# A change to a kernel

A Trainium2 kernel in raw Bass for eight cores. Each change is traced through the code before it is run; then its result is given, and at the end why.

## The inputs

From the reference program:

~~~python
kernel_name = 'mk_prb_d1_jaxref_4096_321ca8'
def setup_inputs(seed: int = 0):
    np.random.seed(seed)
    _w = jnp.asarray
    def _L0_attn_setup():
        import jax, jax.numpy as jnp
        import numpy as np
        H = 4096
        NH = 32
        QR = 1536
        KVR = 512
        RD = 64
        ND = 128
        VD = 128
        QK = RD + ND
        EPS = 1e-06
        THETA = 10000.0
        B, S = (2, 1024)
        def rmsnorm(x, w):
            norm = jnp.sqrt(jnp.sum(x * x, axis=-1, keepdims=True)) * x.shape[-1] ** (-0.5)
            return x / (norm + EPS) * w
        def rope_cos_sin(seq_len):
            inv_freq = 1.0 / THETA ** (jnp.arange(0, RD, 2, dtype=jnp.float32) / RD)
            t = jnp.arange(seq_len, dtype=jnp.float32)
            freqs = jnp.outer(t, inv_freq)
            emb = jnp.concatenate([freqs, freqs], -1)
            return (jnp.cos(emb), jnpp_cos_sin_dummy() if False else jnp.sin(emb))
        def rotate_half(x):
            x1, x2 = jnp.split(x, 2, axis=-1)
            return jnp.concatenate([-x2, x1], axis=-1)
        key = jax.random.key(seed)
        ks = jax.random.split(key, 8)
        sc = 0.02
        return {'hidden_states': jax.random.normal(ks[0], (B, S, H), jnp.float32), 'w_qa': jax.random.normal(ks[1], (H, QR), jnp.float32) * sc, 'g_qa': jnp.ones((QR,), jnp.float32), 'w_qb': jax.random.normal(ks[2], (QR, NH * QK), jnp.float32) * sc, 'w_kva': jax.random.normal(ks[3], (H, KVR + RD), jnp.float32) * sc, 'g_kva': jnp.ones((KVR,), jnp.float32), 'w_kvb': jax.random.normal(ks[4], (KVR, NH * (ND + VD)), jnp.float32) * sc, 'w_o': jax.random.normal(ks[5], (NH * VD, H), jnp.float32) * sc}
    _L0_attn_in = _L0_attn_setup()
    def _L0_ffn_setup():
        import jax, jax.numpy as jnp
        import numpy as np
        OUT, IN, RANK = (4096, 4096, 1024)
        B, T = (4, 4096)
        key = jax.random.key(seed)
        kx, ku, ks, kv = jax.random.split(key, 4)
        x = jax.random.normal(kx, (B, T, IN), dtype=jnp.float32)
        U = jax.random.normal(ku, (OUT, RANK), dtype=jnp.float32) / np.sqrt(OUT)
        S = jax.random.uniform(ks, (RANK,), dtype=jnp.float32, minval=0.1, maxval=10.0)
        S = jnp.sort(S)[::-1]
        V = jax.random.normal(kv, (IN, RANK), dtype=jnp.float32) / np.sqrt(IN)
        return {'x': x, 'U': U, 'S': S, 'V': V}
    _L0_ffn_in = _L0_ffn_setup()
    _d = {
        "L0_attn_hidden_states": _L0_attn_in["hidden_states"],
        "L0_attn_w_qa": _L0_attn_in["w_qa"],
        "L0_attn_g_qa": _L0_attn_in["g_qa"],
        "L0_attn_w_qb": _L0_attn_in["w_qb"],
        "L0_attn_w_kva": _L0_attn_in["w_kva"],
        "L0_attn_g_kva": _L0_attn_in["g_kva"],
        "L0_attn_w_kvb": _L0_attn_in["w_kvb"],
        "L0_attn_w_o": _L0_attn_in["w_o"],
        "L0_ffn_U": _L0_ffn_in["U"],
        "L0_ffn_S": _L0_ffn_in["S"],
        "L0_ffn_V": _L0_ffn_in["V"],
    }
    _x0 = _d["L0_attn_hidden_states"]
    _d["L0_attn_hidden_states"] = jax.random.normal(jax.random.fold_in(jax.random.key(seed), 1), (2, 4096, 4096), dtype=_x0.dtype)
    del _x0
    return _d
~~~

## The kernel

This version passes the check below. Parts that the changes do not touch are left out, as marked.

~~~python
import math
import numpy as np
from contextlib import ExitStack
import concourse.bass as bass
import concourse.mybir as mybir
from concourse.bass_utils import run_bass_kernel_spmd
F32 = mybir.dt.float32
BF16 = mybir.dt.bfloat16
AF = mybir.ActivationFunctionType
ALU = mybir.AluOpType
AX = mybir.AxisListType
D, QR, KVR, NH, RANK = 4096, 1536, 512, 32, 1024
TO, TB = 1024, 4096
RD, ND, VD = 64, 128, 128
DC, QRC, KVC, RC = D // 128, QR // 128, KVR // 128, RANK // 128
TSB, TSO, NQC, KS, NJ = TB // 128, TO // 128, TO // 512, TB // 128, D // 512
KVW, HW, KW = KVR + RD, ND + RD, ND + VD
# ... lines 18 to 45 stand in the diff
    cosq = din("cosq", (128, TO))
    sinq = din("sinq", (128, TO))
    out = nc.dram_tensor("out", [TO, D], F32, kind="ExternalOutput").ap()
    oT_st = nc.dram_tensor("oT_st", [NH, 128, TO], BF16, kind="Internal").ap()
    with ExitStack() as top:
        E = top.enter_context
        def sem(name):
            return E(nc.semaphore(name))
        def at(name, shape, dt, kb):
            return nc.alloc_sbuf_tensor_at(name, shape, dt, offset=16512 + int(kb * 1024))
# ... lines 56 to 59 left out
        ones_f32 = at("ones_f32", [128, 128], F32, 1.25)
        ident_f32 = at("ident_f32", [128, 128], F32, 1.75)
        const_vals = [EPS_LN, 0.0]
# ... lines 63 to 70 stand in the diff
        cosQ = at("cosQ", [128, TO], BF16, 34.53125)
        sinQ = at("sinQ", [128, TO], BF16, 36.53125)
        ropeP = at("ropeP", [128, TB // 2], BF16, 38.53125)
        q_cnT = at("q_cnT", [128, QRC * TO], BF16, 46.53125)
# ... lines 75 to 82 stand in the diff
        u = at("u", [128, KVP], F32, 82.8125)
        kvn_bf = [at(f"kvn_bf{j}", [128, KVR + 128], BF16, 85.125 + 1.25 * j) for j in range(2)]
        stat = at("stat", [128, 32], F32, 87.625)
# ... lines 86 to 97 stand in the diff
        knopeT = [at("knopeT0", [128, TB], BF16, 154.53125), at("knopeT1", [128, TB], BF16, 90.53125)]
        V1h = [at("V1h0", [128, TB], BF16, 162.53125), at("V1h1", [128, TB], BF16, 98.53125)]
        PT = [at(f"PT{i}", [128, 1024], BF16, 106.53125 + 2 * i) for i in range(4)]
        qnopeT = [at(f"qnopeT{i}", [128, TO], BF16, 114.53125 + 2 * i) for i in range(2)]
        qropeM = [at(f"qropeM{i}", [128, TO], BF16, 118.53125 + 2 * i) for i in range(2)]
        qr = at("qr", [128, TO], BF16, 122.53125)
# ... lines 104 to 119 left out
        oTq = at("oTq", [128, 12 * TO], BF16, 46.53125)
        oTk = at("oTk", [128, 16 * TO], BF16, 2.53125)
        oTc = at("oTc", [128, 2 * TO], BF16, 34.53125)
        wo_buf = [at("wo0", [128, NH * 512], BF16, 154.53125), at("wo1", [128, NH * 512], BF16, 90.53125)]
        uT = [at("uT0", [128, RC * 512], BF16, 186.53125), at("uT1", [128, RC * 512], BF16, 122.53125)]
        xres = [at(f"xres{i}", [128, 512], F32, 130.53125 + 2 * i) for i in range(2)]
# ... lines 126 to 138 stand in the diff
        s_sx, v_sx, v_sa = sem("s_sx"), sem("v_sx"), sem("v_sa")
        v_ssu, s_t1, v_d, v_rd, v_s, v_kvn = (sem(n) for n in ("v_ssu", "s_t1", "v_d", "v_rd", "v_s", "v_kvn"))
        v_krs, v_ro, v_kro, v_dg = sem("v_krs"), sem("v_ro"), sem("v_kro"), sem("v_dg")
        t_kcn, t_krp, s_kct, s_krp, v_cen = sem("t_kcn"), sem("t_krp"), sem("s_kct"), sem("s_krp"), sem("v_cen")
        v_km, v_kda, t_kr2, v_kr2 = sem("v_km"), sem("v_kda"), sem("t_kr2"), sem("v_kr2")
        d_wcol = [sem(f"d_wcol{i}") for i in range(4)]
        d_cq = sem("d_cq")
        t_q, s_sq, v_raw, t_ssq = sem("t_q"), sem("s_sq"), sem("v_raw"), sem("t_ssq")
        s_rt, v_ra, v_re, v_ri, v_rB = sem("s_rt"), sem("v_ra"), sem("v_re"), sem("v_ri"), sem("v_rB")
        t_h, v_h = sem("t_h"), sem("v_h")
        d_wqn = [sem(f"d_wqn{i}") for i in range(2)]
        d_wqr = [sem(f"d_wqr{i}") for i in range(2)]
        d_wkv = [sem(f"d_wkv{i}") for i in range(2)]
        t_k, s_k, s_ksq, t_ks = sem("t_k"), sem("s_k"), sem("s_ksq"), sem("t_ks")
        v_kx, v_kd, t_kb, v_kg = sem("v_kx"), sem("v_kd"), sem("t_kb"), sem("v_kg")
        t_qn, v_qn, v_qsn = sem("t_qn"), sem("v_qn"), sem("v_qsn")
        t_qr, v_qr, v_qsr, v_qc = sem("t_qr"), sem("v_qr"), sem("v_qsr"), sem("v_qc")
        t_pm, v_pm, v_rot = sem("t_pm"), sem("v_pm"), sem("v_rot")
        d_qra, d_qrb = sem("d_qra"), sem("d_qrb")
        t_qq, v_row = sem("t_qq"), sem("v_row")
        v_kk, v_qx, v_qd = sem("v_kk"), sem("v_qx"), sem("v_qd")
        t_v, s_v = sem("t_v"), sem("s_v")
        t_s, s_exp, t_av, v_add = sem("t_s"), sem("s_exp"), sem("t_av"), sem("v_add")
        v_ls, t_l, s_ln, s_rl, v_o = sem("v_ls"), sem("t_l"), sem("s_ln"), sem("s_rl"), sem("v_o")
        d_os = [sem(f"d_os{i}") for i in range(2)]
        d_ot = [sem(f"d_ot{i}") for i in range(8)]
        d_wo = [sem(f"d_wo{i}") for i in range(2)]
        d_wo0 = [sem(f"d_wo0_{i}") for i in range(4)]
        d_u = [sem(f"d_u{i}") for i in range(2)]
        d_xr = [sem(f"d_xr{i}") for i in range(2)]
        d_out = [sem(f"d_out{i}") for i in range(2)]
        t_out, v_out = sem("t_out"), sem("v_out")
        NST = 32
        def adds_done(g):
# ... lines 173 to 190 stand in the diff
            e.wait_ge(d_os[1], 16 * (n // 2))
        def store(e, n):
            j, tc, pb = n // TSO, n % TSO, n % 2
            e.wait_ge(v_out, n + 1)
# ... lines 195 to 206 stand in the diff
                    e.wait_ge(t_s, h * NST)
                    for r in (0, RD):
                        e.dma_start(out=qropeM[1][r:r + RD, :], in_=qrot[RD:2 * RD, :]).then_inc(d_qrb, 16)
                if h == 0:
                    for r in (0, RD):
                        e.dma_start(out=qropeM[1][r:r + RD, :], in_=qrot[RD:2 * RD, :]).then_inc(d_qrb, 16)
# ... lines 213 to 215 left out
                if t < NH and t % 2 == 0:
# ... lines 217 to 219 left out
                    for r in (0, RD):
                        e.dma_start(out=qropeM[0][r:r + RD, :], in_=qrot[0:RD, :]).then_inc(d_qra, 16)
# ... lines 222 to 247 left out
            store(e, NJ * TSO - 1)
            for pb in range(2):
# ... lines 250 to 275 stand in the diff
                            in_=w_kvb[:, t * KW:(t + 1) * KW].rearrange("(c p) m -> p c m", p=128)
                            ).then_inc(d_wkv[wb], 16)
                e.dma_start(out=wqn[wb][:].rearrange("p (c m) -> p c m", c=QRC),
                            in_=w_qb[:, t * HW:t * HW + ND].rearrange("(c p) m -> p c m", p=128)
                            ).then_inc(d_wqn[wb], 16)
            def rotary_weights(k):
                for v in range(2):
                    e.dma_start(out=wqr[k % 2][:].rearrange("p (c m) -> p c m", c=QRC)[:, :, v * 64:v * 64 + 64],
# ... lines 284 to 298 stand in the diff
                    e.wait_ge(t_ssq, NQU)
                    e.dma_start(out=cosQ[:], in_=cosq[:, :]).then_inc(d_cq, 16)
# ... lines 301 to 307 stand in the diff
                if t % 2 == 0:
                    k = t // 2
# ... lines 310 to 318 left out
            for j in range(1, NJ):
# ... lines 320 to 323 left out
                else:
                    e.wait_ge(t_out, (j - 1) * TSO)
                e.dma_start(out=wo_buf[wb][:], in_=w_o[j, :, :]).then_inc(d_wo[wb], 16)
                e.dma_start(out=uT[wb][:], in_=uT_in[j, :, :]).then_inc(d_u[wb], 16)
        def vector_program(e):
            e.memset(ones_bf[:], 1.0).then_inc(v_const, 1)
            e.memset(ones_f32[:], 1.0).then_inc(v_const, 1)
            e.memset(w_kva_bf[:].rearrange("p (c m) -> p c m", c=DC)[:, :, KVW:KVP], 1.0).then_inc(v_const, 1)
            for i, val in enumerate(const_vals):
                e.memset(const_sb[:, i:i + 1], val).then_inc(v_const, 1)
            e.memset(kvn_bf[0][:, KVW:], 0.0).then_inc(v_const, 1)
            e.memset(kvn_bf[1][:, KVR:KVW], 0.0).then_inc(v_const, 1)
            e.wait_ge(v_const, NCONST)
            def chain(it):
                S = 16 * (it % 2)
# ... lines 339 to 357 stand in the diff
                e.scalar_tensor_tensor(nv, nm, nm, sa, ALU.mult, ALU.subtract).then_inc(v_nv, 1)
                e.scalar_tensor_tensor(u[:].rearrange("p (b n) -> p b n", b=2),
                                       cwB[:].rearrange("p (b n) -> p b n", b=2), nm,
                                       kv[:].rearrange("p (b n) -> p b n", b=2)[:, :, 0:KVH],
                                       ALU.mult, ALU.add).then_inc(v_u, 1)
                e.wait_ge(v_u, it + 1)
                e.scalar_tensor_tensor(junk[:], u[:, 0:KVR], 1.0, u[:, 0:KVR], ALU.mult, ALU.mult,
                                       accum_out=ssu).then_inc(v_ssu, 1)
# ... lines 366 to 379 stand in the diff
                                       ).then_inc(v_ro, 1)
                e.wait_ge(s_t1, it + 1)
                e.tensor_scalar(d, t1, r, EPS_RMS, ALU.mult, ALU.add).then_inc(v_d, 1)
# ... lines 383 to 385 left out
                if it >= 2:
                    e.wait_ge(t_krp, it - 1)
                kr = kvn_bf[it % 2][:, KVR + RD * (it % 2):KVW + RD * (it % 2)]
                e.tensor_tensor(kr, ropa[:], ropb[:], ALU.add).then_inc(v_kro, 1)
                e.wait_ge(v_rd, it + 1)
# ... lines 391 to 444 stand in the diff
                    e.reduce_max(grow[:, 8:9], krp_ps[:, 128:256], axis=AX.X).then_inc(v_kr2, 1)
            e.wait_ge(v_kr2, 1)
            def rms(hf):
                c = slice(hf * 512, hf * 512 + 512)
                dev = mrB[:, TO + hf * 512:TO + hf * 512 + 512]
                e.wait_ge(s_rt, hf + 1)
                e.tensor_tensor(rstdB[:, c], rstdB[:, c], dev, ALU.mult).then_inc(v_ra, 1)
                e.wait_ge(v_ra, hf + 1)
                e.tensor_scalar(rstdB[:, c], rstdB[:, c], EPS_RMS, None, ALU.add).then_inc(v_re, 1)
                e.wait_ge(v_re, hf + 1)
                e.reciprocal(rstdB[:, c], rstdB[:, c]).then_inc(v_ri, 1)
                e.wait_ge(v_ri, hf + 1)
                e.tensor_tensor(rstdB[:, c], rstdB[:, c], dev, ALU.mult).then_inc(v_rB, 1)
            for n in range(RC * NQC):
                rc, hf = n // NQC, n % NQC
                e.wait_ge(t_h, n + 1)
                e.scalar_tensor_tensor(h1sT[:, rc * TO + hf * 512:rc * TO + hf * 512 + 512], qu_ps[n % 2][:],
                                       SvT[:, rc:rc + 1], mrB[:, TO + hf * 512:TO + hf * 512 + 512],
                                       ALU.mult, ALU.mult).then_inc(v_h, 1)
# ... lines 464 to 466 left out
            def row_sum(g):
                p, a = g % 16, acc[g // 16 % 2]
                e.wait_ge(s_exp, g + 1)
                if p == 1:
                    if g >= 32:
                        e.wait_ge(v_ls, g // 16 - 1)
                    e.tensor_tensor(a[:], PT[(g - 1) % 4][:], PT[g % 4][:], ALU.add).then_inc(v_add, 1)
                elif p > 1:
                    e.wait_ge(v_add, adds_done(g) - 1)
                    e.tensor_tensor(a[:], a[:], PT[g % 4][:], ALU.add).then_inc(v_add, 1)
                if p == 15:
# ... lines 478 to 481 left out
                    e.tensor_tensor(lsum[:], a[:, 0:512], a[:, 512:1024], ALU.add).then_inc(v_ls, 1)
# ... lines 483 to 490 left out
            for h in range(-1, NH):
                t = h + 1
                for i in range(NST):
# ... lines 494 to 497 left out
                    if t < NH:
# ... lines 499 to 519 left out
                        if i == 13 + 6 * (t % 2):
# ... lines 521 to 523 left out
                            e.tensor_tensor(qsqn[:], qnopeT[t % 2][:], qnopeT[t % 2][:], ALU.mult).then_inc(v_qsn, 1)
                        if t % 2 == 0:
                            if i == 18:
# ... lines 527 to 529 left out
                                e.tensor_tensor(qsqr[:], qr[:], qr[:], ALU.mult).then_inc(v_qsr, 1)
                            if i == 17:
# ... lines 532 to 534 left out
                                e.tensor_tensor(qcos[:], qr[:], cosQ[:], ALU.mult).then_inc(v_qc, 1)
                            if i == 22 or i == 24:
# ... lines 537 to 539 left out
                                e.tensor_tensor(qsin[:, c], av_ps[0][:], sinQ[:, c], ALU.mult).then_inc(v_pm, 1)
                            if i == 25:
# ... lines 542 to 546 left out
                                e.tensor_tensor(qrot[:], qcos[:], qsin[:], ALU.add).then_inc(v_rot, 1)
                        if i == 26:
                            e.wait_ge(t_qq, t + 1)
                            e.reduce_max(kmax[:, 1:2], av_ps[0][:, 0:8], axis=AX.X).then_inc(v_qx, 1)
# ... lines 551 to 553 left out
                        if i == 29:
                            e.wait_ge(t_kb, t + 1)
                            e.reduce_max(grow[:, 10:12], av_ps[0][:, 0:256].rearrange("p (a n) -> p a n", a=2),
                                         axis=AX.X).then_inc(v_kg, 1)
                            e.wait_ge(v_kg, t + 1)
                            e.tensor_tensor(grow[:, 12:13], grow[:, 10:11], grow[:, 11:12], ALU.add).then_inc(v_kk, 1)
                            e.wait_ge(v_kk, t + 1)
                            e.tensor_scalar(grow[:, t % 2:t % 2 + 1], grow[:, 12:13], grow[:, 8:9], -0.5 * SCALE,
                                            ALU.add, ALU.mult).then_inc(v_row, 1)
# ... lines 563 to 566 left out
            for n in range(NJ * TSO):
# ... lines 568 to 571 left out
                    e.wait_ge(d_out[pb], 16 * (n // 2))
                e.tensor_tensor(stage[pb][:], out_ps[n % 4], xres[pb][:], ALU.add).then_inc(v_out, 1)
# ... lines 574 to 603 stand in the diff
                    keys_out(it - 2)
                e.wait_ge(v_nv, it + 1)
                e.activation(stat[:, S + 3:S + 4], stat[:, S + 2:S + 3], AF.Sqrt, scale=-1.0, bias=EPS_LN
                             ).then_inc(s_sd, 1)
# ... lines 608 to 622 stand in the diff
                e.activation(rstdB[:, c], ssq_ps[:, c], AF.Sqrt, scale=1.0 / QR).then_inc(s_rt, 1)
            def log_sums(f):
# ... lines 625 to 627 left out
                e.activation(lnl[:], f_ps[f % 2 == 0][:], AF.Ln).then_inc(s_ln, 1)
# ... lines 629 to 633 left out
            for h in range(-1, NH):
                t = h + 1
                for i in range(NST):
                    if i == 0 and 0 <= h:
                        e.wait_ge(t_v, h * 8 + 8)
                        e.activation(V1h[h % 2][:, 7 * 512:], f_ps[1][:], AF.Identity).then_inc(s_v, 1)
# ... lines 640 to 669 left out
                    if h >= 0:
# ... lines 671 to 677 left out
                        e.activation(PT[g % 4][:], s_ps[g % 2][:], AF.Exp, scale=SCALE,
                                     bias=grow[:, h % 2:h % 2 + 1]).then_inc(s_exp, 1)
            log_sums(2 * NH - 1)
            recip(2 * NH - 1)
# ... lines 682 to 698 stand in the diff
                k = kvn_bf[it % 2]
                e.wait_ge(v_kvn, it + 1)
# ... lines 701 to 707 stand in the diff
                i.then_inc(t_kcn, 1)
                if it >= 1:
# ... lines 710 to 750 stand in the diff
                qrc, hf = QUNITS[n]
                e.wait_ge(s_sq, n + 1)
                e.matmul(ssq_ps[:, hf * 512:hf * 512 + 512], ones_bf[:], qsq[n % 2][:], start=(qrc == 0),
# ... lines 754 to 772 stand in the diff
                    e.wait_ge(s_krp, TSB)
                    e.matmul(krp_ps[:, 128:256], ones_bf[:], kd_a[:], start=True, stop=True,
                             skip_group_check=True).then_inc(t_kr2, 1)
            for n in range(RC * NQC):
                rc, hf = n // NQC, n % NQC
                i = QRC + rc
# ... lines 779 to 783 left out
                unit(NQU + n, wcol[i % 4], hf).then_inc(t_h, 1)
                if n == 0:
                    squares(NQU - 1)
            e.wait_ge(v_u, TSB)
            e.wait_ge(s_kct, TSB)
            e.wait_ge(v_kr2, 1)
            e.wait_ge(s_rt, NQC)
# ... lines 791 to 834 left out
            for h in range(-1, NH):
                t = h + 1
                w = t % 2
                for i in range(NST):
                    if h >= 0 and i % 2 == 0:
                        scores(h * NST + i)
                    if t < NH:
# ... lines 842 to 887 left out
                        else:
# ... lines 889 to 898 left out
                            for slot in (2 * half, 2 * half + 1):
                                ts = n * 4 + slot
                                for c in range(KVC):
                                    m = e.matmul(f_ps[n % 2][:, slot * 128:(slot + 1) * 128],
# ... lines 903 to 905 left out
                                                 skip_group_check=True)
# ... lines 907 to 918 left out
                        if t % 2 == 0 and (i == 21 or i == 23):
# ... lines 920 to 925 left out
                            e.matmul(av_ps[0][:], perm2_bf[:], qr[:, n * 512:n * 512 + 512], start=True, stop=True,
                                     skip_group_check=True).then_inc(t_pm, 1)
                        if i == 25:
# ... lines 929 to 934 left out
                            for k in range(TSO):
                                c = slice(k * 128, k * 128 + 128)
                                e.matmul(av_ps[0][:, k:k + 1], qsqn[:, c], ones_bf[:, 0:1], start=True, stop=False,
                                         skip_group_check=True)
# ... lines 939 to 941 left out
                        if i == 28:
                            e.wait_ge(v_kd, t + 1)
                            e.wait_ge(v_qd, t + 1)
                            e.matmul(av_ps[0][:, 0:256], ones_bf[:], kdiag[:], start=True, stop=True,
                                     skip_group_check=True).then_inc(t_kb, 1)
# ... lines 947 to 1014 left out
def make_consts():
# ... lines 1016 to 1021 left out
    sel = np.zeros((128, 256), dtype=np.float32)
    sel[0:64, 0:128] = 1.0
    sel[64:128, 128:256] = 1.0
    return ident, perm2, sel
# ... lines 1026 to 1040 stand in the diff
def by_partition(w):
    return np.ascontiguousarray(w.reshape(-1, 128, w.shape[1]).transpose(1, 0, 2)).reshape(128, -1)
def column_blocks(w):
    return np.stack([by_partition(w[:, j * 512:(j + 1) * 512]) for j in range(NJ)])
def kernel(L0_attn_hidden_states, L0_attn_w_qa, L0_attn_g_qa, L0_attn_w_qb,
           L0_attn_w_kva, L0_attn_g_kva, L0_attn_w_kvb, L0_attn_w_o,
           L0_ffn_U, L0_ffn_S, L0_ffn_V):
    nc = build_program()
    cols = np.concatenate([np.asarray(L0_attn_w_qa, dtype=np.float32),
# ... lines 1050 to 1063 stand in the diff
    for core in range(8):
        b, jq = core // 4, core % 4
        in_maps.append(make_in_map(weights, x[b], jq * TO))
    res = run_bass_kernel_spmd(nc, in_maps, core_ids=list(range(8)))
    outp = np.empty((2, 4096, 4096), dtype=np.float32)
# ... lines 1069 to 1072 left out
~~~

## The check

Each version is built for the chip and then run in the instruction-level simulator with its race detector on. The run must end, and the outputs must be finite and agree with the reference within bounds. A version can fail by a data race, a semaphore race, a deadlock, NaN or inf, wrong values, a read of memory that it has not written, or a refusal by the build. The simulator fills memory that was never written with NaN and refuses most reads of bytes that still belong to an earlier tile.

## Change 1, to the kernel above

~~~diff
--- before.py
+++ after.py
@@ -18,28 +18,28 @@
 EPS_LN, EPS_RMS = 1e-5, 1e-6
 SCALE = (ND + RD) ** (-0.5)
 NW = QRC + RC
-NB, BT = TB // 256, 256
-NSLOT = 5
+NSTR = 3
+NSLOT = TSO + NSTR
+NP0 = 3
+WP, XP = 8, 4
 KVH = 290
 KVP = 2 * KVH
-T0 = TSB - TSO
 SC = 16
 def build_program():
     nc = bass.Bass("TRN2", target_bir_lowering=False)
     def din(name, shape):
         return nc.dram_tensor(name, list(shape), F32, kind="ExternalInput").ap()
-    xb = din("xb", (NB, 128, DC * BT))
+    xb = din("xb", (TSB, 128, DC * 128))
     x = din("x", (TO, D))
     wcols = din("wcols", (NW, 128, DC * 128))
-    g_qa = din("g_qa", (QR,))
+    gs = din("gs", (128, QRC + RC))
     w_qb = din("w_qb", (QR, NH * HW))
     w_kva = din("w_kva", (128, DC * KVW))
     g_kva = din("g_kva", (KVR,))
     w_kvb = din("w_kvb", (KVR, NH * KW))
     w_o = din("w_o", (NJ, 128, NH * 512))
     uT_in = din("uT", (NJ, 128, RC * 512))
-    Sv = din("Sv", (RANK,))
-    tabs = din("tabs", (NB, 128, 256))
+    tabs = din("tabs", (128, TSB * 128))
     ident = din("ident", (128, 128))
     perm2 = din("perm2", (128, 128))
     sel = din("sel", (128, 256))
@@ -63,8 +63,8 @@
         const_sb = at("const_sb", [128, 16], F32, 2.25)
         for i, val in enumerate(const_vals):
             nc.const_aps.register(F32, val, const_sb[:, i:i + 1])
-        g_qaT = at("g_qaT", [128, QRC], F32, 2.3125)
-        SvT = at("SvT", [128, RC], F32, 2.375)
+        gsT = at("gsT", [128, QRC + RC], F32, 2.3125)
+        g_qaT, SvT = gsT[:, 0:QRC], gsT[:, QRC:QRC + RC]
         krss = at("krss", [128, KS], F32, 2.40625)
         NCONST = len(const_vals) + 5
         k_cnT = at("k_cnT", [128, KVC * TB], BF16, 2.53125)
@@ -75,8 +75,8 @@
         rstdB = at("rstdB", [128, TO], F32, 70.53125)
         h1sT = at("h1sT", [128, RC * TO], BF16, 74.53125)
         grow = at("grow", [128, 16], F32, 207.75)
-        dgm = at("dgm", [128, 128], F32, 34.53125)
-        dgr = at("dgr", [128, 128], F32, 35.03125)
+        dgm = [at(f"dgm{i}", [128, 128], F32, 34.53125 + 2 * i) for i in range(2)]
+        dgr = [at(f"dgr{i}", [128, 128], F32, 35.03125 + 2 * i) for i in range(2)]
         junk = at("junk", [128, 512], BF16, 35.53125)
         qsq = [at("qsq0", [128, 512], BF16, 36.53125), at("qsq1", [128, 512], BF16, 37.53125)]
         w_kva_bf = at("w_kva_bf", [128, DC * KVP], BF16, 46.53125)
@@ -86,12 +86,12 @@
         ropa = at("ropa", [128, RD], F32, 87.75)
         ropb = at("ropb", [128, RD], F32, 88)
         kd_a = at("kd_a", [128, 128], BF16, 88.25)
-        X = at("X", [128, NSLOT * DC * BT], BF16, 90.53125)
-        tab = at("tab", [128, NB * 256], BF16, 170.53125)
-        wcol = [at(f"wcol{i}", [128, DC * 128], BF16, (154.53125, 162.53125, 178.53125, 186.53125)[i])
+        tab = k_cnT[:, (KVC - 1) * TB:KVC * TB]
+        X = at("X", [128, NSLOT * DC * 128], BF16, 90.53125)
+        sqx = [at(f"sqx{i}", [128, SC * 128], F32, 178.53125 + 8 * i) for i in range(2)]
+        wcol = [at(f"wcol{i}", [128, DC * 128], BF16, (178.53125, 186.53125, 154.53125, 162.53125)[i])
                 for i in range(4)]
-        sqx = [at(f"sqx{i}", [128, SC * 128], F32, 178.53125 + 8 * i) for i in range(2)]
-        sqs = [at(f"sqs{i}", [128, 128], F32, 88.5 + 0.5 * i) for i in range(2)]
+        sqs = [at(f"sqs{i}", [128, 128], F32, 88.5 + 0.5 * i) for i in range(3)]
         mrB = at("mrB", [128, 2 * TO], F32, 194.53125)
         g_kvaB = at("g_kvaB", [128, KVR], F32, 202.53125)
         cwB = at("cwB", [128, KVP], F32, 204.53125)
@@ -126,13 +126,15 @@
         stage = [at(f"stage{i}", [128, 512], F32, 134.53125 + 2 * i) for i in range(2)]
         s_ps = [E(nc.psum_tensor(f"sps{i}", [128, 1024], F32)) for i in range(2)]
         av_ps = [E(nc.psum_tensor(f"avps{i}", [128, 512], F32)) for i in range(2)]
-        f_ps = [E(nc.psum_tensor(f"fps{i}", [128, 512], F32)) for i in range(2)]
-        kv_ps, gr_ps, kcn_ps, krp_ps, qu_ps = s_ps, f_ps, av_ps[0], av_ps[1], f_ps
+        f_both = E(nc.psum_tensor("fps", [128, 1024], F32))
+        f_ps = [f_both[:, 0:512], f_both[:, 512:1024]]
+        kv_ps, kcn_ps, krp_ps, qu_ps = [s_ps[0], s_ps[1], f_both], av_ps[0], av_ps[1], f_ps
         ssq_ps = s_ps[0]
         out_ps = [s_ps[k // 2][:, (k % 2) * 512:(k % 2) * 512 + 512] for k in range(4)]
         v_const, d_const, d_c32 = sem("v_const"), sem("d_const"), sem("d_c32")
-        d_wk = [sem(f"d_wk{i}") for i in range(4)]
-        d_x0 = [sem(f"d_x0_{i}") for i in range(4)]
+        d_tab = [sem(f"d_tab{i}") for i in range(TSB // 8)]
+        d_wk = [sem(f"d_wk{i}") for i in range(WP)]
+        d_x0 = [sem(f"d_x0_{i}") for i in range(XP)]
         d_x = [sem(f"d_x{i}") for i in range(NSLOT)]
         t_kv, t_cw, v_cw = sem("t_kv"), sem("t_cw"), sem("v_cw")
         v_ssx, v_nm, v_nv, s_sd, v_r, v_u = (sem(n) for n in ("v_ssx", "v_nm", "v_nv", "s_sd", "v_r", "v_u"))
@@ -173,18 +175,19 @@
             return 15 * (g // 16) + max(g % 16, 1)
         def pairs(t):
             return t // 2 + 1
-        QUNITS = [(0, 0), (1, 0), (2, 0), (0, 1), (1, 1), (2, 1)]
-        QUNITS += [(c, hf) for c in range(3, QRC) for hf in range(NQC)]
+        QUNITS = [(c, hf) for c in range(QRC) for hf in range(NQC)]
         NQU = len(QUNITS)
         def chunk_done(e, i):
             if i < QRC:
                 e.wait_ge(t_q, QUNITS.index((i, 1)) + 1)
             else:
                 e.wait_ge(t_h, 2 * (i - QRC) + 2)
-        def xslot(b):
-            return (3 + b) % NSLOT
-        def block_landed(e, b):
-            e.wait_ge(d_x[xslot(b)], 32 * math.ceil(b / NSLOT))
+        def xslot(it):
+            return it if it < TSO else TSO + (it - TSO) % NSTR
+        def tile_landed(e, it):
+            e.wait_ge(d_x[xslot(it)], 16 if it < TSO else 16 * ((it - TSO) // NSTR + 1))
+        def table_landed(e, it):
+            e.wait_ge(d_tab[it // 8], 16)
         Xv = X[:].rearrange("p (s c n) -> p s c n", s=NSLOT, c=DC)
         def heads_stored(e, n):
             e.wait_ge(d_os[0], 16 * (n // 2))
@@ -195,12 +198,10 @@
             e.dma_start(out=out[tc * 128:(tc + 1) * 128, j * 512:(j + 1) * 512], in_=stage[pb][:]
                         ).then_inc(d_out[pb], 16)
         def sync_program(e):
+            e.wait_ge(d_wk[WP // 2], 16)
             e.dma_start(out=ident_f32[:], in_=ident[:, :]).then_inc(d_c32, 16)
             e.dma_start(out=g_kvaB[:], in_=g_kva[None, :].broadcast_to((128, KVR))).then_inc(d_c32, 16)
-            e.dma_start(out=g_qaT[:], in_=g_qa.rearrange("(c p) -> p c", p=128),
-                        allow_slow_non_contiguous=True).then_inc(d_c32, 16)
-            e.dma_start(out=SvT[:], in_=Sv.rearrange("(c p) -> p c", p=128),
-                        allow_slow_non_contiguous=True).then_inc(d_c32, 16)
+            e.dma_start(out=gsT[:], in_=gs[:, :]).then_inc(d_c32, 16)
             for h in range(-1, NH):
                 t = h + 1
                 if h >= 1 and h % 2 == 0:
@@ -250,26 +251,35 @@
                 e.wait_ge(d_out[pb], 16 * NJ * TSO // 2)
         def gpsimd_program(e):
             wk_dst = w_kva_bf[:].rearrange("p (c m) -> p c m", c=DC)
-            for k in range(4):
-                c = slice(8 * k, 8 * k + 8)
+            WC, XC = DC // WP, DC // XP
+            for k in range(WP):
+                if k % (WP // XP) == 0:
+                    j = k * XP // WP
+                    c = slice(XC * j, XC * j + XC)
+                    for it in range(NP0):
+                        e.dma_start(out=Xv[:, xslot(it), c, :],
+                                    in_=xb[it, :, XC * j * 128:(XC * j + XC) * 128].rearrange("p (c n) -> p c n", c=XC)
+                                    ).then_inc(d_x0[j], 16)
+                c = slice(WC * k, WC * k + WC)
                 e.dma_start(out=wk_dst[:, c, 0:KVW],
-                            in_=w_kva[:, 8 * k * KVW:(8 * k + 8) * KVW].rearrange("p (c m) -> p c m", c=8)
+                            in_=w_kva[:, WC * k * KVW:(WC * k + WC) * KVW].rearrange("p (c m) -> p c m", c=WC)
                             ).then_inc(d_wk[k], 16)
-                e.dma_start(out=Xv[:, xslot(0), c, :],
-                            in_=xb[0, :, 8 * k * BT:(8 * k + 8) * BT].rearrange("p (c n) -> p c n", c=8)
-                            ).then_inc(d_x0[k], 16)
-                if k == 0:
+            def tables(g):
+                c = slice(g * 8 * 128, (g + 1) * 8 * 128)
+                e.dma_start(out=tab[:, c], in_=tabs[:, c]).then_inc(d_tab[g], 16)
+            tables(0)
+            for it in range(NP0, TSB):
+                s = xslot(it)
+                if it >= TSO + NSTR:
+                    e.wait_ge(t_kv, it - NSTR + 1)
+                e.dma_start(out=Xv[:, s, :, :], in_=xb[it, :, :].rearrange("p (c n) -> p c n", c=DC)
+                            ).then_inc(d_x[s], 16)
+                if it == NP0:
                     e.dma_start(out=ident_bf[:], in_=ident[:, :]).then_inc(d_const, 16)
                     e.dma_start(out=perm2_bf[:], in_=perm2[:, :]).then_inc(d_const, 16)
                     e.dma_start(out=sel_bf[:], in_=sel[:, :]).then_inc(d_const, 16)
-                    e.dma_start(out=tab[:, 0:256], in_=tabs[0, :, :]).then_inc(d_const, 16)
-            for b in range(1, NB):
-                s = xslot(b)
-                if b >= NSLOT:
-                    e.wait_ge(t_kv, 2 * (b - NSLOT) + 2)
-                e.dma_start(out=Xv[:, s, :, :], in_=xb[b, :, :].rearrange("p (c n) -> p c n", c=DC)
-                            ).then_inc(d_x[s], 16)
-                e.dma_start(out=tab[:, b * 256:b * 256 + 256], in_=tabs[b, :, :]).then_inc(d_x[s], 16)
+                if it in (6, 8, 10):
+                    tables(it // 2 - 2)
             def attention_weights(t):
                 wb = t % 2
                 e.dma_start(out=wkvb[wb][:].rearrange("p (c m) -> p c m", c=KVC),
@@ -284,15 +294,15 @@
                                 in_=w_qb[:, (2 * k + v) * HW + ND:(2 * k + v) * HW + HW].rearrange("(c p) m -> p c m", p=128)
                                 ).then_inc(d_wqr[k % 2], 16)
             for i in range(NW):
-                if i == 0:
-                    e.wait_ge(t_kv, 24)
-                if i == 2:
-                    e.wait_ge(v_sx, TSB)
+                if i < 2:
+                    e.wait_ge(v_sx, TSB - 1 + i)
+                elif i < 4:
+                    e.wait_ge(t_kv, TSB - 4 + i)
                 if i >= 4:
                     chunk_done(e, i - 4)
                 e.dma_start(out=wcol[i % 4][:], in_=wcols[i, :, :]).then_inc(d_wcol[i % 4], 16)
                 if i == 8:
-                    e.wait_ge(v_kro, TSB)
+                    e.wait_ge(t_kv, TSB)
                     attention_weights(0)
                     rotary_weights(0)
                 if i == 18:
@@ -301,7 +311,7 @@
                     e.dma_start(out=sinQ[:], in_=sinq[:, :]).then_inc(d_cq, 16)
             for t in range(1, NH):
                 if t == 1:
-                    chunk_done(e, 18)
+                    chunk_done(e, 16)
                 else:
                     e.wait_ge(t_v, (t - 1) * 8)
                 attention_weights(t)
@@ -339,19 +349,19 @@
                 nm, ssx, nv, sd, r = (stat[:, S + k:S + k + 1] for k in range(5))
                 ssu, t1, d, rd, s = (stat[:, S + k:S + k + 1] for k in range(5, 10))
                 sa = stat[:, S + 11:S + 12]
-                t = (it + 8) % TSB
-                cos = tab[:, it * 128:it * 128 + RD]
-                sin = tab[:, it * 128 + RD:it * 128 + 2 * RD]
-                kv = kv_ps[it % 2]
+                q = it * 128
+                cos = tab[:, q:q + RD]
+                sin = tab[:, q + RD:q + 2 * RD]
+                kv = kv_ps[it % 3]
                 e.wait_ge(t_kv, it + 1)
                 if it >= 1:
                     e.wait_ge(v_krs, it)
-                e.scalar_tensor_tensor(junk[:, 0:128], gr_ps[it % 2][:, 0:128], 1.0 / D, ident_f32[:],
+                e.scalar_tensor_tensor(junk[:, 0:128], kv[:, KVH:KVH + 128], 1.0 / D, ident_f32[:],
                                        ALU.mult, ALU.mult, accum_out=ssx).then_inc(v_ssx, 1)
                 e.tensor_scalar(nm, kv[:, 512 + KVW - KVH:512 + KVW - KVH + 1], -1.0 / D, None, ALU.mult
                                 ).then_inc(v_nm, 1)
                 e.wait_ge(v_ssx, it + 1)
-                e.scalar_tensor_tensor(sa, gr_ps[it % 2][:, 128:129], 1.0 / D, ssx, ALU.mult, ALU.add
+                e.scalar_tensor_tensor(sa, kv[:, KVH + 128:KVH + 129], 1.0 / D, ssx, ALU.mult, ALU.add
                                        ).then_inc(v_sa, 1)
                 e.wait_ge(v_sa, it + 1)
                 e.wait_ge(v_nm, it + 1)
@@ -366,14 +376,12 @@
                 e.wait_ge(s_sd, it + 1)
                 e.reciprocal(r, sd).then_inc(v_r, 1)
                 e.wait_ge(v_r, it + 1)
-                if it >= T0:
-                    if it > T0:
-                        e.wait_ge(t_krp, it)
-                    e.tensor_scalar(dgm[:], ident_f32[:], nm, None, ALU.mult)
-                    e.tensor_scalar(dgr[:], ident_f32[:], r, None, ALU.mult).then_inc(v_dg, 1)
-                if it % 2 == 0 and it >= 2:
-                    b = it // 2
-                    block_landed(e, b)
+                if it < TSO:
+                    if it >= 2:
+                        e.wait_ge(t_krp, it - 1)
+                    e.tensor_scalar(dgm[it % 2][:], ident_f32[:], nm, None, ALU.mult)
+                    e.tensor_scalar(dgr[it % 2][:], ident_f32[:], r, None, ALU.mult).then_inc(v_dg, 1)
+                table_landed(e, it)
                 e.scalar_tensor_tensor(ropa[:], u[:, KVR:KVW], r, cos, ALU.mult, ALU.mult)
                 e.scalar_tensor_tensor(ropb[:, 0:32], u[:, KVR + 32:KVW], r, sin[:, 0:32], ALU.mult, ALU.mult)
                 e.scalar_tensor_tensor(ropb[:, 32:64], u[:, KVR:KVR + 32], r, sin[:, 32:64], ALU.mult, ALU.mult
@@ -391,54 +399,43 @@
                 e.tensor_tensor(s, r, rd, ALU.mult).then_inc(v_s, 1)
                 e.wait_ge(v_kro, it + 1)
                 e.scalar_tensor_tensor(junk[:, 0:RD], kr, 1.0, kr, ALU.mult, ALU.mult,
-                                       accum_out=krss[:, t:t + 1]).then_inc(v_krs, 1)
+                                       accum_out=krss[:, it:it + 1]).then_inc(v_krs, 1)
                 e.wait_ge(v_s, it + 1)
                 e.scalar_tensor_tensor(kvn_bf[it % 2][:, 0:KVR], u[:, 0:KVR], s, g_kvaB[:], ALU.mult, ALU.mult
                                        ).then_inc(v_kvn, 1)
             def square_sums(it):
                 e.wait_ge(s_sx, it + 1)
-                if it >= 2:
-                    e.wait_ge(t_kv, it - 1)
-                e.tensor_reduce(sqs[it % 2][:], sqx[it % 2][:].rearrange("p (c n) -> p n c", c=SC), AX.X, ALU.add
+                if it >= 3:
+                    e.wait_ge(t_kv, it - 2)
+                e.tensor_reduce(sqs[it % 3][:], sqx[it % 2][:].rearrange("p (n c) -> p n c", c=SC), AX.X, ALU.add
                                 ).then_inc(v_sx, 1)
-            def centre(k, part):
-                e.wait_ge(s_krp, T0 + 2 * k + 2)
-                c = slice(part * DC // 2, (part + 1) * DC // 2)
-                e.tensor_tensor(Xv[:, k, c, :], Xv[:, k, c, :],
-                                mrB[:, k * BT:(k + 1) * BT][:, None, :].broadcast_to((128, DC // 2, BT)),
+            def centre(k):
+                e.wait_ge(s_krp, k + 1)
+                e.tensor_tensor(Xv[:, k, :, :], Xv[:, k, :, :],
+                                mrB[:, k * 128:(k + 1) * 128][:, None, :].broadcast_to((128, DC, 128)),
                                 ALU.add).then_inc(v_cen, 1)
-            square_sums(0)
-            square_sums(1)
-            e.wait_ge(d_c32, 64)
-            e.wait_ge(d_const, 64)
+            for it in range(NP0):
+                square_sums(it)
+            e.wait_ge(d_c32, 48)
             e.wait_ge(t_cw, 1)
             e.tensor_copy(cwB[:, 0:KVH], kcn_ps[:, 0:KVH]).then_inc(v_cw, 1)
             e.tensor_copy(cwB[:, KVH:KVP], krp_ps[:, 0:KVH]).then_inc(v_cw, 1)
             e.wait_ge(v_cw, 2)
             for it in range(TSB):
                 chain(it)
-                if it + 2 < TSB:
-                    square_sums(it + 2)
-                if it == T0 + 3:
-                    centre(0, 0)
-                    centre(0, 1)
-                if it == T0 + 5:
-                    centre(1, 0)
-                    centre(1, 1)
-                if it == T0 + 6:
-                    centre(2, 0)
-            centre(2, 1)
+                if it + NP0 < TSB:
+                    square_sums(it + NP0)
+                if it >= TSO and it % 2 == 0 and it < 3 * TSO:
+                    centre((it - TSO) // 2)
             for n, (qrc, hf) in enumerate(QUNITS):
                 e.wait_ge(s_sq, n + 1)
                 e.tensor_scalar(q_cnT[:, qrc * TO + hf * 512:qrc * TO + hf * 512 + 512], qu_ps[n % 2][:],
                                 g_qaT[:, qrc:qrc + 1], None, ALU.mult).then_inc(v_raw, 1)
-                if n == 0:
-                    centre(3, 0)
-                    centre(3, 1)
                 if n == 4:
                     e.wait_ge(v_krs, TSB)
                     e.reduce_max(stat[:, 10:11], krss[:], axis=AX.X).then_inc(v_km, 1)
                     e.wait_ge(v_km, 1)
+                    e.wait_ge(d_const, 48)
                     e.tensor_scalar(kd_a[:], ident_bf[:], stat[:, 10:11], None, ALU.mult).then_inc(v_kda, 1)
                 if n == 8:
                     e.wait_ge(t_kr2, 1)
@@ -574,30 +571,29 @@
         def scalar_program(e):
             e.wait_ge(v_const, NCONST)
             def keys_out(it):
-                t = (it + 8) % TSB
+                t = it
                 e.wait_ge(t_kcn, it + 1)
                 e.activation(k_cnT[:].rearrange("p (c n) -> p c n", c=KVC)[:, :, t * 128:(t + 1) * 128],
                              kcn_ps[:].rearrange("p (c n) -> p c n", c=KVC), AF.Identity).then_inc(s_kct, 1)
                 e.wait_ge(t_krp, it + 1)
                 r = slice(RD * (it % 2), RD * (it % 2) + RD)
                 i = e.activation(ropeP[r, t // 2 * 128:t // 2 * 128 + 128], krp_ps[r, 0:128], AF.Identity)
-                if it >= T0:
+                if it < TSO:
                     i = e.activation(mrB[:].rearrange("p (b n) -> p b n", b=2)[:, :, t * 128:(t + 1) * 128],
                                      krp_ps[:, 128:384].rearrange("p (b n) -> p b n", b=2), AF.Identity)
                 i.then_inc(s_krp, 1)
             def squares(it):
-                b = it // 2
-                if b == 0:
-                    e.wait_ge(d_x0[0], 16)
-                    e.wait_ge(d_x0[1], 16)
+                if it < NP0:
+                    for k in range(SC * XP // DC):
+                        e.wait_ge(d_x0[k], 16 * NP0)
                 else:
-                    block_landed(e, b)
+                    tile_landed(e, it)
                 if it >= 2:
                     e.wait_ge(v_sx, it - 1)
-                e.activation(sqx[it % 2][:].rearrange("p (c n) -> p c n", c=SC),
-                             Xv[:, xslot(b), 0:SC, it % 2 * 128:it % 2 * 128 + 128], AF.Square).then_inc(s_sx, 1)
-            squares(0)
-            squares(1)
+                e.activation(sqx[it % 2][:].rearrange("p (n c) -> p c n", c=SC), Xv[:, xslot(it), 0:SC, :],
+                             AF.Square).then_inc(s_sx, 1)
+            for it in range(NP0):
+                squares(it)
             for it in range(TSB):
                 S = 16 * (it % 2)
                 if it >= 2:
@@ -608,15 +604,16 @@
                 e.wait_ge(v_ssu, it + 1)
                 e.activation(stat[:, S + 6:S + 7], stat[:, S + 5:S + 6], AF.Sqrt, scale=1.0 / KVR
                              ).then_inc(s_t1, 1)
-                if it + 2 < TSB:
-                    squares(it + 2)
+                if it + NP0 < TSB:
+                    squares(it + NP0)
             keys_out(TSB - 2)
-            keys_out(TSB - 1)
             for n in range(NQU):
                 e.wait_ge(t_q, n + 1)
                 if n >= 2:
                     e.wait_ge(t_ssq, n - 1)
                 e.activation(qsq[n % 2][:], qu_ps[n % 2][:], AF.Square).then_inc(s_sq, 1)
+                if n == 0:
+                    keys_out(TSB - 1)
             e.wait_ge(t_ssq, NQU)
             for hf in range(NQC):
                 c = slice(hf * 512, hf * 512 + 512)
@@ -682,17 +679,17 @@
         def tensor_program(e):
             e.wait_ge(v_const, NCONST)
             def project(it, c):
-                b, i2 = it // 2, it % 2
-                xs = Xv[:, xslot(b), c, i2 * 128:i2 * 128 + 128]
+                kv = kv_ps[it % 3]
+                xs = Xv[:, xslot(it), c, :]
                 w = c * KVP
                 first, last = c == 0, c == DC - 1
-                e.matmul(kv_ps[i2][:, 0:KVH], xs, w_kva_bf[:, w:w + KVH], start=first, stop=last)
-                i = e.matmul(kv_ps[i2][:, 512:512 + KVH], xs, w_kva_bf[:, w + KVH:w + KVP], start=first, stop=last)
+                e.matmul(kv[:, 0:KVH], xs, w_kva_bf[:, w:w + KVH], start=first, stop=last, skip_group_check=True)
+                i = e.matmul(kv[:, 512:512 + KVH], xs, w_kva_bf[:, w + KVH:w + KVP], start=first, stop=last)
                 if c >= SC:
-                    i = e.matmul(gr_ps[i2][:, 0:128], xs, xs, start=(c == SC), stop=last)
+                    i = e.matmul(kv[:, KVH:KVH + 128], xs, xs, start=False, stop=last, skip_group_check=True)
                 if last:
                     e.wait_ge(v_sx, it + 1)
-                    i = e.matmul(gr_ps[i2][:, 128:129], sqs[i2][:], ones_f32[:, 0:1], start=True, stop=True,
+                    i = e.matmul(kv[:, KVH + 128:KVH + 129], sqs[it % 3][:], ones_f32[:, 0:1], start=False, stop=True,
                                  skip_group_check=True)
                 return i
             def to_keys(it):
@@ -701,7 +698,7 @@
                 if it >= 1:
                     e.wait_ge(s_kct, it)
                 else:
-                    e.wait_ge(d_const, 64)
+                    e.wait_ge(d_const, 48)
                 for c in range(KVC):
                     i = e.matmul(kcn_ps[:, c * 128:(c + 1) * 128], k[:, c * 128:(c + 1) * 128], ident_bf[:],
                                  start=(c == 0), stop=(c == KVC - 1), skip_group_check=True)
@@ -710,41 +707,44 @@
                     e.wait_ge(s_krp, it)
                 i = e.matmul(krp_ps[:, 0:128], k[:, KVR:KVR + 128], ident_bf[:], start=True, stop=True,
                              skip_group_check=True)
-                if it >= T0:
-                    e.wait_ge(v_dg, it - T0 + 1)
-                    e.matmul(krp_ps[:, 128:256], ones_f32[:], dgm[:], start=True, stop=True, skip_group_check=True)
-                    i = e.matmul(krp_ps[:, 256:384], ones_f32[:], dgr[:], start=True, stop=True,
+                if it < TSO:
+                    e.wait_ge(v_dg, it + 1)
+                    e.matmul(krp_ps[:, 128:256], ones_f32[:], dgm[it % 2][:], start=True, stop=True,
+                             skip_group_check=True)
+                    i = e.matmul(krp_ps[:, 256:384], ones_f32[:], dgr[it % 2][:], start=True, stop=True,
                                  skip_group_check=True)
                 i.then_inc(t_krp, 1)
-            for k in range(4):
+            for k in range(WP):
+                if k % (WP // XP) == 0:
+                    e.wait_ge(d_x0[k * XP // WP], 16 * NP0)
                 e.wait_ge(d_wk[k], 16)
-                e.wait_ge(d_x0[k], 16)
-                for c in range(8 * k, 8 * k + 8):
-                    for it in range(2):
-                        i = project(it, c)
-                        if c == DC - 1:
-                            i.then_inc(t_kv, 1)
+                chunks = range(k * DC // WP, (k + 1) * DC // WP)
+                for c in chunks:
                     w = c * KVP
                     e.matmul(kcn_ps[:, 0:KVH], ones_bf[:], w_kva_bf[:, w:w + KVH],
                              start=(c == 0), stop=(c == DC - 1))
                     i = e.matmul(krp_ps[:, 0:KVH], ones_bf[:], w_kva_bf[:, w + KVH:w + KVP],
                                  start=(c == 0), stop=(c == DC - 1))
-            i.then_inc(t_cw, 1)
-            for it in range(2, TSB):
-                b = it // 2
-                if it % 2 == 0:
-                    block_landed(e, b)
-                e.wait_ge(v_u, it - 1)
+                if k == WP - 1:
+                    i.then_inc(t_cw, 1)
+                for it in range(NP0):
+                    for c in chunks:
+                        i = project(it, c)
+                    if k == WP - 1:
+                        i.then_inc(t_kv, 1)
+            for it in range(NP0, TSB):
+                tile_landed(e, it)
+                e.wait_ge(v_u, it - NP0 + 1)
                 for c in range(DC):
-                    if c == DC // 2:
-                        to_keys(it - 2)
+                    if c == 8 and it == NP0 + 1:
+                        to_keys(1)
+                    if c == 24:
+                        to_keys(0 if it == NP0 else it - 2)
                     i = project(it, c)
                 i.then_inc(t_kv, 1)
             def unit(n, w, hf):
                 for c in range(DC):
-                    if n == 0 and c == 8:
-                        to_keys(TSB - 2)
-                    i = e.matmul(qu_ps[n % 2][:], w[:, c * 128:(c + 1) * 128], Xv[:, 2 * hf:2 * hf + 2, c, :],
+                    i = e.matmul(qu_ps[n % 2][:], w[:, c * 128:(c + 1) * 128], Xv[:, 4 * hf:4 * hf + 4, c, :],
                                  start=(c == 0), stop=(c == DC - 1), skip_group_check=True)
                 return i
             def squares(n):
@@ -754,19 +754,18 @@
                          stop=(qrc == QRC - 1), skip_group_check=True).then_inc(t_ssq, 1)
             for n, (qrc, hf) in enumerate(QUNITS):
                 e.wait_ge(d_wcol[qrc % 4], 16 * (qrc // 4 + 1))
-                if n < 2:
-                    e.wait_ge(v_sa, TSB - 1 + n)
-                else:
+                if n >= 2:
                     e.wait_ge(v_raw, n - 1)
                 if n == 0:
-                    e.wait_ge(v_cen, 4)
-                if n == QUNITS.index((0, 1)):
-                    e.wait_ge(v_cen, 8)
+                    e.wait_ge(v_u, TSB - 2)
+                    e.wait_ge(v_cen, TSO)
                 unit(n, wcol[qrc % 4], hf).then_inc(t_q, 1)
                 if n == 0:
+                    to_keys(TSB - 2)
+                    e.wait_ge(v_u, TSB - 1)
+                elif n == 1:
                     to_keys(TSB - 1)
-                    e.wait_ge(v_u, TSB - 1)
-                else:
+                if n >= 1:
                     squares(n - 1)
                 if n == 6:
                     e.wait_ge(v_kda, 1)
@@ -1026,15 +1025,15 @@
 def make_in_map(weights, x_full, r):
     cos, sin = make_tables()
     ident, perm2, sel = make_consts()
-    order = (np.arange(TB) + TO + r) % TB
-    own = order[TB - TO:]
-    xo = x_full[order].reshape(NB, BT, DC, 128).transpose(0, 3, 2, 1)
+    order = (np.arange(TB) + r) % TB
+    own = order[0:TO]
+    xo = x_full[order].reshape(TSB, 128, DC, 128).transpose(0, 3, 2, 1)
     sgn = np.concatenate([-sin[:, 0:32], sin[:, 32:64]], axis=1)
     tab = np.concatenate([cos, sgn], axis=1)[order]
     m = dict(weights)
-    m.update(xb=np.ascontiguousarray(xo).reshape(NB, 128, DC * BT),
+    m.update(xb=np.ascontiguousarray(xo).reshape(TSB, 128, DC * 128),
              x=np.ascontiguousarray(x_full[own]),
-             tabs=np.ascontiguousarray(tab.reshape(NB, 2, 128, 128).transpose(0, 2, 1, 3)).reshape(NB, 128, 256),
+             tabs=np.ascontiguousarray(tab.reshape(TSB, 128, 128).transpose(1, 0, 2)).reshape(128, TSB * 128),
              cosq=np.tile(cos[own].T, (2, 1)), sinq=np.tile(sin[own].T, (2, 1)),
              ident=ident, perm2=perm2, sel=sel)
     return m
@@ -1050,14 +1049,14 @@
                            np.asarray(L0_ffn_V, dtype=np.float32)], axis=1)
     weights = {
         "wcols": np.stack([by_partition(cols[:, i * 128:(i + 1) * 128]) for i in range(NW)]),
-        "g_qa": np.ascontiguousarray(L0_attn_g_qa, dtype=np.float32),
         "w_qb": np.ascontiguousarray(L0_attn_w_qb, dtype=np.float32),
         "w_kva": by_partition(np.asarray(L0_attn_w_kva, dtype=np.float32)),
         "g_kva": np.ascontiguousarray(L0_attn_g_kva, dtype=np.float32),
         "w_kvb": np.ascontiguousarray(L0_attn_w_kvb, dtype=np.float32),
         "w_o": column_blocks(np.asarray(L0_attn_w_o, dtype=np.float32)),
         "uT": column_blocks(np.asarray(L0_ffn_U, dtype=np.float32).T),
-        "Sv": np.ascontiguousarray(L0_ffn_S, dtype=np.float32),
+        "gs": np.ascontiguousarray(np.concatenate([np.asarray(L0_attn_g_qa, dtype=np.float32).reshape(QRC, 128),
+                                                   np.asarray(L0_ffn_S, dtype=np.float32).reshape(RC, 128)]).T),
     }
     x = np.asarray(L0_attn_hidden_states, dtype=np.float32)
     in_maps = []
~~~

### Trace

**Step 1. Inventory in diff order.**
- Constants and inputs: `NSTR = 3`, `NSLOT = 11`, `NP0 = 3`, `WP, XP = 8, 4`. `xb` becomes per-tile, `tabs` is (128, 4096), and `gs` merges two vectors.
- SBUF: `gsT`, paired `dgm`/`dgr`, `tab` inside `k_cnT`, 11-slot `X`, permuted `wcol`, three `sqs`.
- PSUM: `f_both` joins two banks, `kv_ps` has three entries, and the gram moves into the kv bank.
- Semaphores: `d_tab[4]`, `d_wk[8]`, `d_x[11]`.
- Helpers: `QUNITS`, `xslot`, `tile_landed`, `table_landed`.
- Sync and GpSimd: three constant loads, a new prologue, table loads, new wcol guards, and `chunk_done(e, 16)`.
- Vector: `chain`, `square_sums`, `centre`, later `d_const` wait.
- Scalar: `keys_out`, `squares`, late `keys_out(TSB - 1)`.
- Tensor: `project`, `to_keys`, prologue, main loop, Q units.
- Host: `order`, `xo`, `tabs`, `gs`.

**Step 2. SBUF placement.** `X` is 11·32·128·2 = 90112 bytes = 88 KB, so 90.53125 to 178.53125, ending where `sqx[0]` begins. `sqx` ends at 194.53125, the start of `mrB`. `sqs` ends at 90.0. `gsT` is 80 bytes, ending at 2.390625, before `krss` at 2.40625. `dgm[1]`/`dgr[1]` occupy 36.53 to 37.53, over `qsq[0]`. Scalar writes `qsq[0]` only after `t_q` 1, which Tensor issues after `to_keys(7)`. The areas are disjoint in space or in time.

**Step 3. Can `keys_out` destroy table rows that are still needed?** `tab` is block 3 of `k_cnT`. `keys_out(it)` writes block 3 columns it·128 to it·128+127, precisely tile `it`'s table. It waits `t_kcn` it+1, whose matmuls wait `v_kvn` it+1, issued after `chain(it)` read cos and sin. Tile 0 touches columns 0..127, tile 17 columns 2176..2303, tile 31 columns 3968..4095. No other tile's table is touched. Can a table DMA land over keys? `tables(3)` covers tiles 24..31, and `chain(24)` waits `d_tab[3]` before its keys can exist. Both directions are ordered.

**Step 4. Slot reuse.** Tiles 0..7 keep slots 0..7. Tile 8 takes slot 8, tile 11 slot 8 again, tile 31 slot 10. Tile 11's load waits `t_kv` 9, meaning tile 8 is projected, and that projection's last matmul waited `v_sx` 9, so Scalar's reads are also done. `tile_landed(11)` wants 32 on `d_x[8]`; two loads give 32. Prologue: three loads of 16 per `d_x0[j]` give the awaited 48. Chunks 8j..8j+7 match k = 2j and 2j+1. `squares` uses chunks 0..15 and waits `d_x0[0]` and `d_x0[1]`.

**Step 5. wcol over live data.** `wcol[0]` is `sqx[0]`: last reader `square_sums(30)`, guard `v_sx` 31. `wcol[1]` is `sqx[1]`: guard 32. `wcol[2]` is slot 8, whose last tile is 29: guard `t_kv` 30. `wcol[3]` is slot 9, tile 30: guard 31. Slot 10 holds tile 31, and `attention_weights(0)` waits `t_kv` 32. The exact offsets of `wkvb`, `wqn`, `wqr` are left out. Loads for head 1 formerly waited on chunk 18, the last in the buffer at 178.53; now that buffer is `wcol[0]`, last used by chunk 16, and the wait says 16.

**Step 6. PSUM layout and bits.** Bank 0 of each kv tile holds kv 0..289, gram 290..417, and sum 418; bank 1 holds 512..801. Is the gram's `start=False` at c = 16 adding to an old tile? The c = 0 matmul with `start=True` clears the bank's bits across all four quadrants, as the Trainium skill's PSUM page states; nothing else starts in that bank before c = 16. Column 418 is likewise clear and is overwritten. The sum of both is all 32 chunks. The mean column, 512+286 = 798, is a ones column. Banks total 2+2+1+1+2 = 8.

**Step 7. PSUM reuse.** `project(3)` into `kv_ps[0]` waits `v_u` 1; `chain` waited on `v_ssx`, `v_nm` and `v_sa` before u, so all reads of tile 0 are complete. Tiles 29, 30, 31 use `f_both`, `s_ps[0]`, `s_ps[1]`. Unit 0 writes `f_ps[0]` after `v_u` 30. `squares(0)` writes `ssq_ps`, which is `s_ps[0]`, after `v_u` 31. `s_ps[1]` waits for the later `v_u` TSB. No reader remains in any of them.

**Step 8. Is there a cycle in the first trips?** `square_sums(0..2)` have no `t_kv` wait. `project(3)` runs `to_keys(0)` at c = 24, needing `chain(0)`. `chain(2)` waits `t_krp` 1, supplied there. `project(4)` runs `to_keys(1)` at c = 8, needing `chain(1)` and `s_kct` 1; Scalar trip 2 gives `keys_out(0)`. At c = 24 `to_keys(2)` needs `s_kct` 2, from `keys_out(1)` in Scalar trip 3. Trip 2 ends after `v_ssu` 3 and `squares(5)`, which need `chain(2)` and `v_sx` 4, the latter following `chain(0)`. Neither needs `project(4)` complete.

**Step 9. Middle and last trips.** In `project(20)`, `to_keys(18)` needs `keys_out(17)`, in Scalar trip 19, which follows `squares(21)` of trip 18. Tile 21 needs `t_kv` 19, long reached. At the end, `to_keys(29)` is in `project(31)`, `to_keys(30)` follows unit 0, and `to_keys(31)` follows unit 1. Scalar does `keys_out(30)`, square 0, `keys_out(31)`; `to_keys(31)` needs only `s_kct` 31 and `chain(31)`, and `squares(0)` needs `s_sq` 1, issued before `keys_out(31)`. Everything advances.

**Step 10. `sqs`, `sqx`, centring.** `square_sums(it)` waits `t_kv` it-2, tile it-3, the former reader of `sqs[it % 3]`. The `sqx` write and read both use layout (n c). `centre(k)` runs at it = 8, 10, ..., 22 for k = 0..7, each after `t_kv` 9 or more, and reads `mrB` after `s_krp` k+1. Eight increments meet `v_cen` 8. `dgm[it % 2]` waits `t_krp` it-1, the reader two tiles earlier.

**Step 11. Constants and units.** `d_c32` gets three loads, 48; `d_const` three, 48. Vector's use of `ident_bf` now waits `d_const` itself. `QUNITS` gives chunk i done at 2i+2, and `ssq_ps` starts once per bank. `Xv[:, 4 * hf:4 * hf + 4, c, :]` is 4·128 = 512 columns.

**Step 12. Host data.** `order` starts at r, so own rows are tiles 0..7, and t = it gives the same key positions as (it+8)%32 did formerly. `xo` is (tile, feature, chunk, token). `tabs` puts the token on partitions with column it·128. `gs` is (20,128) transposed, matching (128,20).

**Step 13. Weighing.** No fault was found. The riskiest access is `tab` inside `k_cnT`, closed by `to_keys` waiting `e.wait_ge(v_kvn, it + 1)`; next is the unstarted gram group, closed by c = 0's `start=first`. What remains open is the unprinted attention buffer offsets. The forecast is that the version should pass.

Verdict before the run: it passes the check (chance of passing: 88 in 100).

### Result

The version passed the check. It also gave the right result on a Trainium2 chip.

## Why change 1 passed

A near version deadlocked:

~~~text
DeadlockException: Deadlock detected!
simulate(): machine quiescent with 5 timeline(s) still parked — deadlock:
  Core 0: PE waits for ACT, ACT waits for PE.
  Core 0: PE is stuck at I-16293 (EventSemaphore, just before kernel.py:752): s_sq (Sem167) is 0 and must be >= 1. ACT I-7152 (Activation, kernel.py:615) would add 1, but comes 5 instructions after I-7147, where ACT is stuck; 23 more instructions would add to it.
  Core 0: ACT is stuck at I-7147 (EventSemaphore, just before kernel.py:576): t_kcn (Sem152) is 31 and must be >= 32. PE I-16300 (Matmult, kernel.py:702) would add 1, but comes 7 instructions after I-16293, where PE is stuck.
[cut]
~~~

From that version to this one:

~~~diff
--- before.py
+++ after.py
@@ -608,5 +608,4 @@
                     squares(it + NP0)
             keys_out(TSB - 2)
-            keys_out(TSB - 1)
             for n in range(NQU):
                 e.wait_ge(t_q, n + 1)
@@ -614,4 +613,6 @@
                     e.wait_ge(t_ssq, n - 1)
                 e.activation(qsq[n % 2][:], qu_ps[n % 2][:], AF.Square).then_inc(s_sq, 1)
+                if n == 0:
+                    keys_out(TSB - 1)
             e.wait_ge(t_ssq, NQU)
             for hf in range(NQC):
@@ -763,8 +764,8 @@
                     to_keys(TSB - 2)
                     e.wait_ge(v_u, TSB - 1)
-                else:
+                elif n == 1:
+                    to_keys(TSB - 1)
+                if n >= 1:
                     squares(n - 1)
-                if n == 1:
-                    to_keys(TSB - 1)
                 if n == 6:
                     e.wait_ge(v_kda, 1)
~~~

The tightest place is the handover from the last key tile to the Q squares, where PE and ACT wait on each other in program order. In this version PE runs unit 0, `to_keys(30)`, unit 1, `to_keys(31)`, then `squares(0)`, which waits `s_sq` 1. ACT runs `keys_out(30)`, the first `AF.Square`, then `keys_out(31)`, which waits `t_kcn` 32. `to_keys(31)` needs `s_kct` 31 and `s_krp` 31, both from `keys_out(30)`, so it needs nothing that follows on ACT. The first square needs only `t_q` 1, from unit 0.

The near version had `keys_out(TSB - 1)` ahead of the Q loop on ACT, and `squares(n - 1)` ahead of `to_keys(TSB - 1)` at n = 1 on PE. Its message shows exactly that: PE stuck with `s_sq` 0 of 1, ACT stuck with `t_kcn` 31 of 32, and each missing increment later on the other stuck queue. The rule comes from the code and the message: each engine passes its waits in program order.

By the printed order, either of the two moves would open this cycle alone (not run). This version makes both, in `if n == 0: keys_out(TSB - 1)` and `elif n == 1: to_keys(TSB - 1)`.

The trace in hindsight. The forecast was right. Step 9 decided it: it walked the ends of both queues and saw `squares(0)` and `keys_out(31)` released in turn.

One phrase in step 9 is false: "`to_keys(31)` needs only `s_kct` 31 and `chain(31)`". It also waits `s_krp` 31, which `keys_out(30)` gives, so the conclusion stands. The other counts recompute, among them 90112 bytes, `t_kv` 9 for tile 11 and 24 Q units behind `ssq_ps`.

Step 13 ranked the table inside `k_cnT` as riskiest; the near run points to the step 9 order instead.

Step 5 rested on left-out offsets of the attention buffers. The passing result settles that doubt for this version.

To carry over. When work is moved across the tail of a software pipeline between two engines, write both queues' last trips side by side and check that each wait's increment lies ahead of the other queue's next unmet wait.
